# A change to a kernel

A Trainium2 kernel in raw Bass. Each change is traced through the code before it is run; then its result is given, and at the end why.

## The inputs

The reference program's inputs, by name, type and shape:

~~~text
x: float32 [32, 64, 128]
ctx_1024: float32 [32, 64, 128]
mask_Bx1xS2_ik1: int32 [32, 1, 64]
L0_xattn_Wq: float32 [128, 128]
L0_xattn_bq: float32 [128]
L0_xattn_Wk: float32 [128, 128]
L0_xattn_bk: float32 [128]
L0_xattn_Wv: float32 [128, 128]
L0_xattn_bv: float32 [128]
L0_xattn_Wo: float32 [128, 128]
L0_xattn_bo: float32 [128]
L0_ffn_wg: float32 [128, 8]
L0_ffn_w1: float32 [8, 128, 512]
L0_ffn_b1: float32 [8, 512]
L0_ffn_w2: float32 [8, 512, 128]
L0_ffn_b2: float32 [8, 128]
L1_xattn_Wq: float32 [128, 128]
L1_xattn_bq: float32 [128]
L1_xattn_Wk: float32 [128, 128]
L1_xattn_bk: float32 [128]
L1_xattn_Wv: float32 [128, 128]
L1_xattn_bv: float32 [128]
L1_xattn_Wo: float32 [128, 128]
L1_xattn_bo: float32 [128]
L1_xattn_g0: float32 [128]
L1_xattn_beta0: float32 [128]
L1_ffn_W: float32 [32, 128, 128]
L1_ffn_b: float32 [32, 128]
L1_ffn_ids: int32 [8]
L1_ffn_weights: float32 [8]
~~~

## The kernel

This version passes the check below. Parts that the changes do not touch are left out, as marked.

~~~python
from contextlib import ExitStack
import numpy as np
import concourse.bass as bass
from concourse import mybir
F32 = mybir.dt.float32
BF16 = mybir.dt.bfloat16
F16 = mybir.dt.float16
I32 = mybir.dt.int32
ALU = mybir.AluOpType
ACT = mybir.ActivationFunctionType
AX = mybir.AxisListType.X
P = 128
SEQS, LEN, D = 32, 64, 128
TOKENS = SEQS * LEN
TILES = TOKENS // P
PER = 2
GROUPS = TILES // PER
GC = PER * P
NSEQ = PER * P // LEN
TOPK = int(np.log(LEN))
PAD = 68
EXPERTS, HID = 8, 512
HC = HID // P
CAP = -(-2 * TOKENS // EXPERTS)
SLOTS = EXPERTS * CAP
SC = CAP // P
CHUNKS = EXPERTS * SC
PAIRS = 2 * TILES
MARKS = (6, 13, 19)
ACT_FROM, POOL_FROM = 19, 27
STEP = CAP + P
TO_P = 1.5 * 2.0 ** 23 * P
BRIDGE = 5
WARM_UP = 19
HALF = CAP // 2
AHEAD = 5
ADAPTERS, PICKS = 32, 8
EPS = 1e-5
GATE_EPS = 1e-9
SCALE = float(1.0 / np.sqrt(np.float32(D)))
SENTINEL = -3e38
CHOSEN = 3e38
MASKED = -1e9
FOREIGN = -1e30
# ... lines 45 to 65 left out
    before = np.triu(np.ones((P, P)), 1)
# ... lines 67 to 75 left out
    centre = np.eye(P) - 1.0 / D
    return np.concatenate([np.eye(P), fwd, c1, c2, before, count, small, seg.reshape(P, -1), centre],
                          axis=1).astype(np.float32)
def build(nc, x, ctx, mask, Wq0, bq0, Wk0, bk0, Wv0, bv0, Wo0, bo0, wg, w1, b1, w2, b2,
          Wq1, bq1, Wk1, bk1, Wv1, bv1, Wo1, bo1, g0, beta0, WA, bA, ids, weights, consts, out):
    es = ExitStack()
    with es:
        def sb(name, shape, dt=F32):
            return es.enter_context(nc.sbuf_tensor(name, shape, dt))
        def pb(name):
            return es.enter_context(nc.psum_tensor(name, [P, 512], F32))
        def sem(name):
            return es.enter_context(nc.semaphore(name))
        xbuf = nc.dram_tensor("expert_rows_in", [1 + TOKENS, D], F32, kind="Internal").ap()
        ybuf = nc.dram_tensor("expert_rows_out", [SLOTS, D], F32, kind="Internal").ap()
        cst = sb("cst", [P, 8 * P + EXPERTS * 2 * TILES])
        ident = cst[:, 0:128]
# ... lines 93 to 95 left out
        before = cst[:, 512:640]
# ... lines 97 to 104 left out
        centre = cst[:, 896 + 2 * TILES * EXPERTS:1024 + 2 * TILES * EXPERTS]
# ... lines 106 to 114 left out
        wg_s = sb("wg_s", [P, EXPERTS])
# ... lines 116 to 176 left out
        rows36 = sb("rows36", [36, P])
        cols36 = sb("cols36", [P, 36])
# ... lines 179 to 186 left out
        wq1 = sb("wq1", [P, D])
        wk1 = sb("wk1", [P, D])
        wv1 = sb("wv1", [P, D])
        wo1 = sb("wo1", [P, D])
        wT_g = sb("wT_g", [P, 4, D])
        wkT, wvT, woT, wqC = (wT_g[:, i, :] for i in range(4))
        w2c = sb("w2c", [P, 3, D])
        woC, wqk, wk_bq = (w2c[:, i, :] for i in range(3))
        wvb = sb("wvb", [P, 2, D])
        wvo, v_row = wvb[:, 0, :], wvb[:, 1, :]
        spread = sb("spread", [P, 3, P])
        kb2 = sb("kb2", [P, 2])
# ... lines 199 to 229 left out
        ve3 = sb("ve3", [P, GROUPS + 3, 3, PER])
        rstd3 = sb("rstd3", [P, GROUPS + 3, 3, PER])
        x3T_g = sb("x3T_g", [P, GC])
        x3b_g = sb("x3b_g", [P, 2, PER, D])
# ... lines 234 to 236 left out
        bank = [pb(f"bank{i}") for i in range(8)]
# ... lines 238 to 248 left out
        s_w2_in = sem("s_w2_in")
        s_rows_in = sem("s_rows_in")
        s_b2_in = sem("s_b2_in")
        s_l1w_in = sem("s_l1w_in")
        s_vec_in = sem("s_vec_in")
        s_mask_in = sem("s_mask_in")
        s_masked = sem("s_masked")
        s_ad_in = sem("s_ad_in")
        s_zf_out = sem("s_zf_out")
        s_warm = sem("s_warm")
        s_xh2_out = sem("s_xh2_out")
        s_marked = sem("s_marked")
        s_marked_act = sem("s_marked_act")
        s_marked_pool = sem("s_marked_pool")
        s_apart = sem("s_apart")
        s_wgc_ev = sem("s_wgc_ev")
        s_place = sem("s_place")
        s_table = sem("s_table")
        s_row_of = sem("s_row_of")
        s_pset = sem("s_pset")
        s_power = sem("s_power")
        s_bset = sem("s_bset")
        s_bv0_in = sem("s_bv0_in")
        s_bv0_rep = sem("s_bv0_rep")
        s_vo = sem("s_vo")
        s_vo_ev = sem("s_vo_ev")
# ... lines 275 to 286 left out
        s_corr = sem("s_corr")
        s_corr_ev = sem("s_corr_ev")
        s_maxed = sem("s_maxed")
        s_exped = sem("s_exped")
        s_chosen = sem("s_chosen")
        s_sT = sem("s_sT")
        s_sT_ev = sem("s_sT_ev")
        s_spec = sem("s_spec")
        s_sv = sem("s_sv")
# ... lines 296 to 311 left out
        s_wT = sem("s_wT")
        s_wT_ev = sem("s_wT_ev")
        s_w2 = sem("s_w2")
        s_w2_ev = sem("s_w2_ev")
        s_w3 = sem("s_w3")
# ... lines 317 to 319 left out
        s_cT = sem("s_cT")
        s_cT_ev = sem("s_cT_ev")
# ... lines 322 to 362 left out
        def tiles(t, g):
            return t[:, bass.ds(PER * g, PER), :]
        def tokens_of(ap):
            return ap.rearrange("(t b) l d -> (b l) t d", b=2)
        block = es.enter_context(nc.Block())
        LAST = GROUPS - 1
        PARTS = (slice(0, 2), slice(2, 4), slice(4, 8), slice(8, 16))
        def sweep(step, lag):
            for j in range(GROUPS + lag):
                step(j, j)
        def out_bank(k):
            return 6 if k < GROUPS else 0
        def kv_banks(j):
            return ((bank[2], bank[3]), (bank[5], bank[4]), (bank[2], bank[3]), (bank[5], bank[4]),
                    (bank[0], bank[1]), (bank[7], bank[6]), (bank[2], bank[3]), (bank[5], bank[4]))[j]
        def on(k, lag):
            return lag <= k <= LAST + lag
        @block.sync
        def _(sp):
# ... lines 382 to 392 left out
            for w, dst in ((Wq1, wq1), (Wk1, wk1), (Wv1, wv1), (Wo1, wo1)):
                sp.dma_start(dst[:], w).then_inc(s_l1w_in, 16)
            sp.dma_start(rows36[0:32, :], b1.rearrange("e (c h) -> (e c) h", c=HC)).then_inc(s_rows_in, 16)
            for i, b in enumerate((bq1, bk1, bv1, bo1)):
                sp.dma_start(rows36[32 + i:33 + i, :], b.unsqueeze(0)).then_inc(s_rows_in, 16)
            sp.dma_start(wg_s[:], wg).then_inc(s_wg_in, 16)
            sp.dma_start(ids_b[:], ids.partition_broadcast(P)).then_inc(s_ad_in, 16)
            sp.dma_start(w_b[:], weights.partition_broadcast(P)).then_inc(s_ad_in, 16)
# ... lines 401 to 422 left out
            for i in range(2):
                sp.wait_ge(s_out_done[i], 8 * GROUPS)
            sp.wait_ge(s_zf_out, 16)
            sp.wait_ge(s_xh2_out, 16 * GROUPS)
            sp.wait_ge(s_y_out, 16 * EXPERTS)
        @block.gpsimd
        def _(pool):
# ... lines 430 to 440 left out
            def deviation(part):
                cols = PARTS[part]
                pool.wait_ge(s_var1, part + 1)
                pool.tensor_tensor(rstd1[:, cols], ve1[:, cols], power[:, cols], ALU.pow).then_inc(s_rstd1, 1)
# ... lines 445 to 475 left out
            pool.wait_ge(s_zf_out, 16)
            pool.wait_ge(s_xh2_out, 16 * GROUPS)
            for e in range(EXPERTS):
                if e > 1:
                    pool.wait_ge(s_xrT, e)
                for c in range(SC):
                    pool.indirect_dma_start(out=xr_g[:, e % 2, c, :], out_offset=None, in_=xbuf,
                                            in_offset=bass.IndirectOffsetOnAxis(
                                                ap=row_of[:, e * SC + c:e * SC + c + 1], axis=0)
                                            ).then_inc(s_xr_first[c // 2] if e == 0 else s_xr_in[e % 2], 16)
                if e == 1:
                    pool.wait_ge(s_ad_in, 64)
# ... lines 488 to 497 left out
            def gather(t):
                for k in range(2):
                    pool.indirect_dma_start(out=y_all[:, t, k, :], out_offset=None, in_=ybuf,
                                            in_offset=bass.IndirectOffsetOnAxis(
                                                ap=from_slot[:, k, t:t + 1], axis=0)
                                            ).then_inc(g_in[t % len(g_in)], 16)
            def deviations(nth, slot, rows):
                pool.wait_ge(s_var3, nth)
                pool.tensor_tensor(rstd3[:, slot, rows, :], ve3[:, slot, rows, :],
                                   neghalf[:, 0:3 * PER].rearrange("p (n t) -> p n t", n=3)[:, rows, :],
                                   ALU.pow).then_inc(s_rstd3_ok, 1)
# ... lines 509 to 521 left out
        def _(act):
# ... lines 523 to 528 left out
            def normalise(j):
                for t in range(PER):
                    last = act.activation(xh_g[:, t, :], x_all[:, bass.ds(PER * j + t, 1), :].rearrange("p a d -> p (a d)"),
                                          ACT.Identity, bias=nmr1[:, bass.ds(PER * j + t, 1)],
                                          scale=rstd1[:, bass.ds(PER * j + t, 1)])
                last.then_inc(s_xh, 1)
            act.wait_ge(s_nmr1, 1)
            normalise(0)
            def turned_ctx(j):
                act.wait_ge(s_ctxT, j + 1)
                act.activation(tiles(kT_all, j), bank[1 + j % 2][:, 0:GC].rearrange("p (t k) -> p t k", t=PER),
                               ACT.Copy).then_inc(s_ctxT_ev, 1)
            def step(j, k):
                if on(k, 0):
                    act.wait_ge(s_dft, j + 1)
                    if k > 0:
                        act.wait_ge(s_proj, j)
                    act.activation(xcf_g[:].rearrange("p n t f -> p (n t f)"), bank[0][:, :], ACT.Copy
                                   ).then_inc(s_dft_ev, 1)
                if on(k, 2):
                    act.wait_ge(s_sT, j - 1)
                    if k > 2:
                        act.wait_ge(s_spec, j - 2)
                    act.activation(sT_g[:], bank[4][:, 0:GC], ACT.Copy).then_inc(s_sT_ev, 1)
                if on(k, 1):
                    act.wait_ge(s_corr, j)
                    if k > 1:
                        act.wait_ge(s_chosen, j - 1)
                    act.activation(corr_g[:, :, 0:LEN], bank[3][:, 0:GC].rearrange("p (s l) -> p s l", s=NSEQ),
                                   ACT.Copy).then_inc(s_corr_ev, 1)
                if k < LAST:
                    if k in (0, 1, 3):
                        act.wait_ge(s_nmr1, 2 if k == 0 else 3 if k == 1 else 4)
                    normalise(j + 1)
                if on(k, 1):
                    act.wait_ge(s_maxed, j)
                    act.activation(exp_g[:], diff_g[:], ACT.Exp).then_inc(s_exped, 1)
                if on(k, 5):
                    act.wait_ge(s_logit, j - 4)
                    act.activation(tiles(lg_all, j - 5),
                                   bank[7][:, GC:GC + PER * EXPERTS].rearrange("p (t e) -> p t e", t=PER),
                                   ACT.Copy).then_inc(s_logit_ev, 1)
                if on(k, 0):
                    act.wait_ge(s_qv, j + 1)
                    if k > 0:
                        act.wait_ge(s_qk, j)
                    lo, hi = slice(0, P // 2), slice(P // 2, P)
                    q, v = bank[2][:, 0:GC], bank[1][:, 0:GC]
                    act.activation(q_g[:, :, 0, :], q.rearrange("p (t d) -> p t d", t=PER), ACT.Copy)
                    act.activation(q_g[lo, :, 1, :], q[hi].rearrange("p (t d) -> p t d", t=PER), ACT.Copy)
                    act.activation(q_g[hi, :, 1, :], q[lo].rearrange("p (t d) -> p t d", t=PER), ACT.Copy
                                   ).then_inc(s_q_ev, 1)
                    act.wait_ge(s_proj, j + 1)
                    act.activation(v_all[:, bass.ds(PER * j, PER), 0, :], v.rearrange("p (t d) -> p t d", t=PER),
                                   ACT.Copy)
                    act.activation(v_all[lo, bass.ds(PER * j, PER), 1, :], v[hi].rearrange("p (t d) -> p t d", t=PER),
                                   ACT.Copy)
                    act.activation(v_all[hi, bass.ds(PER * j, PER), 1, :], v[lo].rearrange("p (t d) -> p t d", t=PER),
                                   ACT.Copy).then_inc(s_v_ev, 1)
                if k == 1:
                    act.wait_ge(s_wT, 1)
                    act.activation(wT_g[:].rearrange("p n d -> p (n d)"), bank[6][:, :], ACT.Copy).then_inc(s_wT_ev, 1)
                    act.wait_ge(s_cT, 1)
                    act.activation(cols36[:], bank[5][:, 0:36], ACT.Copy).then_inc(s_cT_ev, 1)
                    act.wait_ge(s_cT_ev, 1)
                    for i, c in enumerate((32, 34, 35)):
                        last = act.activation(spread[:, i, :], ident, ACT.Identity, bias=cols36[:, c:c + 1], scale=0.0)
                    last.then_inc(s_wT_ev, 1)
                if k == 2:
                    act.wait_ge(s_w2, 1)
                    act.activation(w2c[:].rearrange("p n d -> p (n d)"), bank[6][:, 0:3 * D], ACT.Copy)
                    act.activation(kb2[:], bank[6][:, 3 * D:3 * D + 2], ACT.Copy, scale=SCALE).then_inc(s_w2_ev, 1)
                if k == 3:
                    act.wait_ge(s_w3, 1)
                    act.activation(wvb[:].rearrange("p n d -> p (n d)"), bank[7][:, 0:2 * D], ACT.Copy)
                    act.activation(wgc[:], bank[7][:, GC:GC + EXPERTS], ACT.Copy).then_inc(s_wgc_ev, 1)
                if on(k, 4):
                    act.wait_ge(s_xT2, j - 3)
                    if k > 4:
                        act.wait_ge(s_logit, j - 4)
                    act.activation(xT2_g[:], bank[7][:, 0:GC], ACT.Copy).then_inc(s_xT2_ev, 1)
                if GROUPS <= k < GROUPS + GROUPS // PER:
                    for i in range(PER):
                        turned_ctx(PER * (k - GROUPS) + i)
            sweep(step, 5)
            def keys_values(j):
                act.wait_ge(s_kv, j + 1)
                kc, vb = kv_banks(j)
                act.activation(tiles(kT_all, j), kc[:, 0:GC].rearrange("p (t k) -> p t k", t=PER),
                               ACT.Identity, bias=kb2[:, 0:1], scale=SCALE)
                act.activation(tiles(penalty, j), kc[:, GC:2 * GC].rearrange("p (t k) -> p t k", t=PER),
                               ACT.Identity, bias=kb2[:, 1:2], scale=SCALE)
                act.activation(vw_all[:, PER * j:PER * j + PER, 0, :],
                               vb[:, 0:GC].rearrange("p (t d) -> p t d", t=PER), ACT.Copy).then_inc(s_kv_act, 1)
            for j in range(2):
                keys_values(j)
            act.wait_ge(s_place, 1)
            for i in range(ACT_FROM, POOL_FROM):
                last = act.activation(apart[:, i - ACT_FROM, :], minus_count[:], ACT.Square,
                                      bias=minus_place[:, i // TILES, i % TILES:i % TILES + 1], scale=-1.0)
            last.then_inc(s_apart, 1)
            act.wait_ge(s_apart, 1)
            for i in range(ACT_FROM, POOL_FROM):
                last = act.activation(hot_place[:, i, :], apart[:, i - ACT_FROM, :], ACT.Relu,
                                      bias=row_id[:, i % TILES:i % TILES + 1], scale=minus_id[:, i % TILES:i % TILES + 1])
            last.then_inc(s_marked_act, 1)
            for j in (2, 4, 6):
# ... lines 636 to 639 left out
            def evict_rows(e):
                act.wait_ge(s_xrT, e + 2)
                act.wait_ge(s_f1, HC * e)
                act.activation(xrT_g[:], bank[5][:, :], ACT.Copy).then_inc(s_xrT_ev, 1)
            def gelu(e, first=False):
                for c in range(HC):
                    act.wait_ge(s_f1, HC * e + c + 1)
                    if not first:
                        act.wait_ge(s_f2, e)
                    act.activation(h_g[:, c, :], bank[1 + c][:, :], ACT.Gelu,
                                   bias=cols36[:, bass.ds(HC * e + c, 1)]).then_inc(s_gelu, 1)
            for i in range(2):
                act.wait_ge(s_xrT, i + 1)
# ... lines 653 to 660 left out
            act.wait_ge(s_aT, 1)
            act.activation(a_mat[:], bank[0][:, 128:256], ACT.Copy).then_inc(s_aT_ev, 1)
            def pair(columns):
                return columns.rearrange("p (t d) -> p t d", t=PER)
            def squared(g):
                act.wait_ge(s_pv, g + 1)
                for t in range(PER):
                    last = act.activation(square_g[:, g % 2, t, :], bank[4 + 2 * (g % 2)][:, 2 * t * D:(2 * t + 1) * D],
                                          ACT.Square, scale=float(D) ** -0.5, accum_out=squares[:, g % 2, t:t + 1])
                last.then_inc(s_squared, 1)
            def turned_x2(g):
                act.wait_ge(s_x2T, g + 1)
                if g > 0:
                    act.wait_ge(s_scr, g)
                act.activation(x2T_g[:], bank[0][:, 0:GC], ACT.Copy).then_inc(s_x2T_ev, 1)
                act.wait_ge(s_off2, g + 1)
                act.activation(tiles(x2b_all, g), pair(bank[2][:, 0:GC]), ACT.Copy).then_inc(s_x2b_ev, 1)
            def turned_x3(g):
                act.wait_ge(s_x3T, g + 1)
                if g > 0:
                    act.wait_ge(s_ad, g)
                act.activation(x3T_g[:], bank[5][:, 0:GC], ACT.Copy).then_inc(s_x3T_ev, 1)
            def exponentials(g):
                act.wait_ge(s_scr_max, g + 1)
                if g > 0:
                    act.wait_ge(s_pT, g)
                for t in range(PER):
                    last = act.activation(p_g[:, t, :], sc_g[:, g % 2, t, :], ACT.Exp, bias=nmax[:, g % 2, t:t + 1],
                                          accum_out=psums[:, g % 2, t:t + 1])
                last.then_inc(s_p_ok, 1)
            def offset_x3(g):
                act.wait_ge(s_off3, g + 1)
                if g > 1:
                    act.wait_ge(s_fin, g - 1)
                act.activation(x3b_g[:, g % 2], pair(bank[2][:, 0:GC]), ACT.Copy).then_inc(s_x3b_ev, 1)
            def turned_p(g):
                act.wait_ge(s_pT, g + 1)
                if g > 0:
                    act.wait_ge(s_pv, g)
                act.activation(pT_g[:], bank[1][:, 0:GC], ACT.Copy).then_inc(s_pT_ev, 1)
            act.activation(warm[:, 0:1], warm[:, 1:2], ACT.Exp)
            for k in range(LAST):
# ... lines 703 to 730 left out
        def _(pe):
# ... lines 732 to 738 left out
            def turn_ctx(j):
                if j == 0:
                    pe.wait_ge(s_v_ev, GROUPS)
                elif j == 1:
                    pe.wait_ge(s_qk, GROUPS)
                else:
                    pe.wait_ge(s_ctxT_ev, j - 1)
                for t in range(PER):
                    last = pe.transpose(bank[1 + j % 2][:, t * P:(t + 1) * P], ctx_all[:, PER * j + t, :], ident)
                last.then_inc(s_ctxT, 1)
            def step(j, k):
                if on(k, 0):
                    pe.wait_ge(s_xh, j + 1)
                    if k in (0, 2):
                        pe.wait_ge(s_ctx_in0 if k == 0 else s_ctx_in1, 16)
                    if k > 0:
                        pe.wait_ge(s_dft_ev, j)
                    for t in range(PER):
                        pe.matmul(bank[0][:, t * P:(t + 1) * P], xh_g[:, t, :], fwd, start=True, stop=True)
                        last = pe.matmul(bank[0][:, GC + t * P:GC + (t + 1) * P], ctx_all[:, PER * j + t, :], fwd,
                                         start=True, stop=True)
                    last.then_inc(s_dft, 1)
                if on(k, 2):
                    pe.wait_ge(s_chosen, j - 1)
                    if k > 2:
                        pe.wait_ge(s_sT_ev, j - 2)
                    for t in range(PER):
                        last = pe.transpose(bank[4][:, t * P:(t + 1) * P],
                                            s_g[:, 2 * t:2 * t + 2, :].rearrange("p s l -> p (s l)"), ident)
                    last.then_inc(s_sT, 1)
                if on(k, 1):
                    pe.wait_ge(s_qk, j)
                    if k > 1:
                        pe.wait_ge(s_corr_ev, j - 1)
                    for t in range(PER):
                        pe.matmul(bank[3][:, t * P:(t + 1) * P], qk_g[:, t, 0, :], c1, start=True, stop=False)
                        last = pe.matmul(bank[3][:, t * P:(t + 1) * P], qk_g[:, t, 1, :], c2, start=False, stop=True)
                    last.then_inc(s_corr, 1)
                if on(k, 3):
                    pe.wait_ge(s_sv, j - 2)
                    if k == 3:
                        pe.wait_ge(s_w2_ev, 1)
                    if k > GROUPS:
                        pe.wait_ge(s_agg, j - 3)
                    elif k > 3:
                        pe.wait_ge(s_x1, j - 3)
                    for t in range(PER):
                        pe.matmul(bank[6][:, t * P:(t + 1) * P], sv_g[:, t, 0, :], c1, start=True, stop=False)
                        last = pe.matmul(bank[6][:, t * P:(t + 1) * P], sv_g[:, t, 1, :], c2, start=False, stop=True)
                    last.then_inc(s_inv, 1)
                if on(k, 2):
                    pe.wait_ge(s_sT_ev, j - 1)
                    if k == 2:
                        pe.wait_ge(s_cT_ev, 1)
                    else:
                        pe.wait_ge(s_sv, j - 2)
                    pe.matmul(bank[5][:, 0:GC], fwd, sT_g[:], start=True, stop=True).then_inc(s_spec, 1)
                if on(k, 5):
                    pe.wait_ge(s_xT2_ev, j - 4)
                    for t in range(PER):
                        last = pe.matmul(bank[7][:, GC + t * EXPERTS:GC + (t + 1) * EXPERTS],
                                         xT2_g[:, t * P:(t + 1) * P], wgc[:], start=True, stop=True)
                    last.then_inc(s_logit, 1)
                if on(k, 0):
                    pe.wait_ge(s_dft_ev, j + 1)
                    if k == 0:
                        pe.wait_ge(s_bset, 1)
                    if k > 0:
                        pe.wait_ge(s_qk, j)
                    pe.matmul(bank[2][:, :].rearrange("p (n t d) -> p n t d", n=2, t=PER), at_dc[:],
                              bias3[:, 0:2 * D].rearrange("p (n d) -> p n d", n=2).unsqueeze(2).to_broadcast(
                                  [P, 2, PER, D]), start=True, stop=False, skip_group_check=True)
                    for n, w in ((0, wq0[:]), (1, wv0k0[:, D:2 * D])):
                        for t in range(PER):
                            last = pe.matmul(bank[2][:, (PER * n + t) * D:(PER * n + t + 1) * D], xcf_g[:, n, t, :], w,
                                             start=False, stop=True, skip_group_check=True)
                    last.then_inc(s_qv, 1)
                    if k > 0:
# ... lines 817 to 824 left out
                if on(k, 4):
                    pe.wait_ge(s_x1, j - 3)
                    if k == 4:
                        pe.wait_ge(s_wgc_ev, 1)
                    else:
                        pe.wait_ge(s_logit_ev, j - 4)
                    for t in range(PER):
                        last = pe.transpose(bank[7][:, t * P:(t + 1) * P], x1_all[:, PER * (j - 4) + t, :], ident)
                    last.then_inc(s_xT2, 1)
                if on(k, 3):
                    pe.wait_ge(s_agg, j - 2)
                    if k == GROUPS:
                        pe.wait_ge(s_dft_ev, GROUPS)
                    elif k > GROUPS:
                        pe.wait_ge(s_x1, j - 3)
                    for t in range(PER):
                        last = pe.matmul(bank[out_bank(k)][:, GC + t * D:GC + (t + 1) * D],
                                         agg_g[:, 2 * t:2 * t + 2, :].rearrange("p s l -> p (s l)"), wo0[:],
                                         start=True, stop=True)
                    last.then_inc(s_outp, 1)
                if k == 1:
                    pe.wait_ge(s_l1w_in, 64)
                    for i, w in enumerate((wk1, wv1, wo1)):
                        pe.transpose(bank[6][:, i * D:(i + 1) * D], w[:], ident)
                    pe.matmul(bank[6][:, 3 * D:4 * D], wq1[:], centre, start=True, stop=True).then_inc(s_wT, 1)
                    pe.wait_ge(s_rows_in, 80)
                    pe.transpose(bank[5][:, 0:36], rows36[:], ident[0:36, 0:36]).then_inc(s_cT, 1)
                if k == 2:
                    pe.wait_ge(s_wT_ev, 2)
                    pe.matmul(bank[6][:, 0:D], woT, centre, start=True, stop=True)
                    pe.matmul(bank[6][:, D:2 * D], wkT, wqC, start=True, stop=True)
                    pe.matmul(bank[6][:, 2 * D:3 * D], wkT, spread[:, 0, :], start=True, stop=True)
                    pe.matmul(bank[6][:, 3 * D:3 * D + 1], wqC, cols36[:, 33:34], start=True, stop=True)
                    pe.matmul(bank[6][:, 3 * D + 1:3 * D + 2], spread[:, 0, :], cols36[:, 33:34], start=True, stop=True
                              ).then_inc(s_w2, 1)
                if k == 3:
                    pe.wait_ge(s_vo_ev, 1)
                    pe.matmul(bank[7][:, 0:D], wvT, woC, start=True, stop=True)
                    pe.matmul(bank[7][:, D:2 * D], spread[:, 1, :], woC, start=True, stop=False)
                    pe.matmul(bank[7][:, D:2 * D], spread[:, 2, :], centre, start=False, stop=True)
                    pe.wait_ge(s_wg_in, 16)
                    pe.matmul(bank[7][:, GC:GC + EXPERTS], centre, wg_s[:], start=True, stop=True).then_inc(s_w3, 1)
                if GROUPS <= k < GROUPS + GROUPS // PER:
                    for i in range(PER):
                        turn_ctx(PER * (k - GROUPS) + i)
            sweep(step, 5)
            pe.wait_ge(s_ctxT_ev, GROUPS)
            pe.wait_ge(s_sv, GROUPS)
            pe.wait_ge(s_corr_ev, GROUPS)
            def keys_values(j):
                kc, vb = kv_banks(j)
                pe.matmul(kc[:, 0:GC], wqk, tiles(kT_all, j), start=True, stop=True)
                pe.matmul(kc[:, GC:2 * GC], wk_bq, tiles(kT_all, j), start=True, stop=True)
                for t in range(PER):
                    last = pe.matmul(vb[:, t * D:(t + 1) * D], kT_all[:, PER * j + t, :], wvo, start=True, stop=True)
                last.then_inc(s_kv, 1)
            keys_values(0)
            pe.wait_ge(s_onehot, 1)
            pe.wait_ge(s_logit_ev, GROUPS)
            ranks = bank[7][:, 0:PAIRS * EXPERTS]
            pe.matmul(ranks, before16[:], hot[:].rearrange("p e k t -> p (e k t)"), start=True, stop=False)
            pe.matmul(ranks, ones16[:], running[:].rearrange("p e k t -> p (e k t)"),
                      start=False, stop=True).then_inc(s_counted, 1)
            keys_values(1)
            pe.wait_ge(s_kv_act, 1)
# ... lines 890 to 894 left out
            keys_values(5)
            def table(pairs, begin=False, end=False):
                for i in pairs:
                    last = pe.matmul(bank[6][:, 4 * D - CHUNKS:4 * D], hot_place[:, i, :], hot_chunk[:, i, :],
                                     start=(begin and i == pairs[0]), stop=(end and i == pairs[-1]))
                return last
# ... lines 901 to 914 left out
            def turn_rows(e, half, nth):
                pe.wait_ge(s_xr_in[half], 16 * SC * nth)
                pe.wait_ge(s_xrT_ev, e + 1)
                for c in range(SC):
                    last = pe.transpose(bank[5][:, c * P:(c + 1) * P], xr_g[:, half, c, :], ident)
                last.then_inc(s_xrT, 1)
            def first_half_turned(i):
                pe.wait_ge(s_xr_first[i], 16 * SC // 2)
                for c in range(SC // 2):
                    last = pe.transpose(bank[5 * i][:, c * P:(c + 1) * P], xr_g[:, 0, i * SC // 2 + c, :], ident)
                last.then_inc(s_xrT, 1)
            def first_half_layer(i):
                pe.wait_ge(s_xrT_ev, i + 1)
                for c in range(HC):
                    last = pe.matmul(bank[1 + c][:, i * HALF:(i + 1) * HALF], w1_g[:, c * P:(c + 1) * P],
                                     xrT_g[:, i * HALF:(i + 1) * HALF], start=True, stop=True)
                    if i == 1:
                        last.then_inc(s_f1, 1)
            def expert(e, next_half=None, nth=None, first=False):
                if not first:
                    pe.wait_ge(s_xrT_ev, e + 2)
# ... lines 936 to 970 left out
            pe.wait_ge(s_abg, 16)
            pe.transpose(bank[0][:, 128:256], a_sum[:], ident).then_inc(s_aT, 1)
            both = bank[2][:, 0:GC].rearrange("p (t d) -> p t d", t=PER)
            def scores(g):
# ... lines 975 to 985 left out
                pe.matmul(both, at_all[:], bias3[:, 2 * D:3 * D].unsqueeze(1).to_broadcast([P, PER, D]),
                          start=False, stop=True).then_inc(s_off2, 1)
                pe.wait_ge(s_x2T_ev, g + 1)
                if g > 0:
# ... lines 990 to 994 left out
            def turn_x3(g):
                pe.wait_ge(s_x3, g + 1)
                if g > 0:
                    pe.wait_ge(s_x3T_ev, g)
                for t in range(PER):
                    last = pe.transpose(bank[5][:, t * P:(t + 1) * P], x_all[:, PER * g + t, :], ident)
                last.then_inc(s_x3T, 1)
            def offset_x3(g):
                pe.wait_ge(s_x2b_ev, min(g + 4, GROUPS))
                if g > LAST - 3:
                    pe.wait_ge(s_x3b_ev, g)
                pe.matmul(both, ident, tiles(x_all, g), start=True, stop=False)
                pe.matmul(both, w_rep[:], b_sel[:].unsqueeze(1).to_broadcast([P, PER, D]),
                          start=False, stop=True).then_inc(s_off3, 1)
            def turn_p(g):
                pe.wait_ge(s_p_ok, g + 1)
                if g > 0:
                    pe.wait_ge(s_pT_ev, g)
                for t in range(PER):
                    last = pe.transpose(bank[1][:, t * P:(t + 1) * P], p_g[:, t, :], ident)
                last.then_inc(s_pT, 1)
            def adapter(g):
                pe.wait_ge(s_x3T_ev, g + 1)
                if g > 0:
                    pe.wait_ge(s_fin, g)
                for t in range(PER):
                    last = pe.matmul(bank[3][:, t * D:(t + 1) * D], x3T_g[:, t * P:(t + 1) * P], a_mat[:],
                                     start=True, stop=True)
                last.then_inc(s_ad, 1)
            def weighted(g):
                pe.wait_ge(s_pT_ev, g + 1)
                if g > 1:
                    pe.wait_ge(s_x3, g - 1)
                for t in range(PER):
                    last = pe.matmul(bank[4 + 2 * (g % 2)][:, 2 * t * D:2 * (t + 1) * D], pT_g[:, t * P:(t + 1) * P],
                                     vw_all[:, PER * g + t, :, :].rearrange("p n d -> p (n d)"),
                                     start=True, stop=True)
                last.then_inc(s_pv, 1)
# ... lines 1033 to 1061 left out
        def _(v):
# ... lines 1063 to 1071 left out
            def statistics(part):
                v.wait_ge((s_x_in0, s_x_in0, s_x_in1, s_x_in2)[part], 16)
                v.nop(nofuse=True)
                cols = PARTS[part]
                for t in range(cols.start, cols.stop):
                    v.bn_stats(st1[:, t, :], x_all[:, t, :])
                v.drain()
                for t in range(cols.start, cols.stop):
                    v.bn_aggr(mv1[:, t, :], st1[:, t, :])
                v.drain()
                v.tensor_scalar(ve1[:, cols], mv1[:, cols, 1], EPS, None, ALU.add).then_inc(s_var1, 1)
            def mean_over_deviation(part):
                cols = PARTS[part]
                v.wait_ge(s_rstd1, part + 1)
                v.scalar_tensor_tensor(out=nmr1[:, cols], in0=mv1[:, cols, 0], scalar=-1.0, in1=rstd1[:, cols],
                                       op0=ALU.mult, op1=ALU.mult).then_inc(s_nmr1, 1)
# ... lines 1088 to 1112 left out
            def rank_logits(j):
                v.wait_ge(s_logit_ev, j + 1)
                for t in range(PER):
                    v.max(ranked[:, PER * j + t, :], lg_all[:, PER * j + t, :])
                v.drain()
                for t in range(PER):
                    v.max_index(chosen[:, PER * j + t, :], ranked[:, PER * j + t, :], lg_all[:, PER * j + t, :])
            def step(j, k):
                def aggregate():
                    if on(k, 3):
                        v.wait_ge(s_inv, j - 2)
                        if k > 3:
                            v.wait_ge(s_outp, j - 3)
                        rs = rs_all[:, bass.ds(j - 3, 1), :].rearrange("p a s -> p (a s)").unsqueeze(2)
                        v.tensor_tensor(agg_g[:], bank[6][:, 0:GC].rearrange("p (s l) -> p s l", s=NSEQ),
                                        rs.to_broadcast([P, NSEQ, LEN]), ALU.mult).then_inc(s_agg, 1)
                if on(k, 1):
                    v.wait_ge(s_corr_ev, j)
                    v.nop(nofuse=True)
                    for q in range(NSEQ):
# ... lines 1133 to 1181 left out
                if k == 0:
                    mean_over_deviation(2)
                    statistics(3)
                    v.wait_ge(s_bv0_in, 32)
                    v.tensor_scalar(bvo_rep[:], ident, 0.0, bv0_c[:], ALU.mult, ALU.add).then_inc(s_bv0_rep, 1)
                if k == 2:
                    v.wait_ge(s_ad_in, 64)
# ... lines 1189 to 1207 left out
            def one_hots(cols):
                n = cols.stop - cols.start
                v.tensor_tensor(hot[:, :, :, cols],
                                picks[:, :, cols].unsqueeze(1).to_broadcast([P, EXPERTS, 2, n]),
                                expert_id.unsqueeze(2).unsqueeze(3).to_broadcast([P, EXPERTS, 2, n]), ALU.is_equal)
# ... lines 1213 to 1246 left out
            v.tensor_tensor(spread_lg[:], ranked[:], ranked[:, :, 0:1].to_broadcast([P, TILES, EXPERTS]), ALU.subtract)
            v.wait_ge(s_rstd2_ok, GROUPS)
            v.drain()
            v.tensor_tensor(spread_lg[:], spread_lg[:], rstd2[:].unsqueeze(2).to_broadcast([P, TILES, EXPERTS]),
# ... lines 1251 to 1256 left out
            for j in (3, 5, 7):
# ... lines 1258 to 1263 left out
                v.tensor_copy(vw_all[:, PER * j:PER * j + PER, 0, :],
                              vb[:, 0:GC].rearrange("p (t d) -> p t d", t=PER)).then_inc(s_kv_dve, 1)
            def first_layer(e, first=False):
                if not first:
                    v.wait_ge(s_f1, HC * e)
                v.tensor_copy(w1_g[:], w1_all[:, bass.ds(e, 1), :].rearrange("p a h -> p (a h)")).then_inc(s_w1c, 1)
# ... lines 1270 to 1330 left out
            def expert_out(e):
                v.wait_ge(s_f2, e + 1)
                if e > 0:
                    v.wait_ge(s_y_out, 16 * e)
                v.tensor_tensor(y_g[:], bank[6][:, :].rearrange("p (s d) -> p s d", s=SC),
                                b2_b[:, e:e + 1, :].to_broadcast([P, SC, D]), ALU.add).then_inc(s_y, 1)
# ... lines 1337 to 1341 left out
            def gated_rows(g):
                for k in range(2):
                    for t in range(PER):
                        i = PER * g + t
                        if k == 0:
                            v.wait_ge(g_in[i % len(g_in)], 32 * (i // len(g_in) + 1))
                        last = v.scalar_tensor_tensor(out=x1_all[:, i, :], in0=y_all[:, i, k, :],
                                                      scalar=gate[:, k, i:i + 1],
                                                      in1=x1_all[:, i, :], op0=ALU.mult, op1=ALU.add)
                    if k == 0:
                        v.drain()
                last.then_inc(s_x2, 1)
            def scaled_scores(g):
                v.wait_ge(s_scr, g + 1)
                if g > 1:
                    v.wait_ge(s_p_ok, g - 1)
                for t in range(PER):
                    last = v.scalar_tensor_tensor(out=sc_g[:, g % 2, t, :], in0=bank[7][:, t * P:(t + 1) * P],
                                                  scalar=rstd3[:, g, 0, t:t + 1], in1=penalty[:, PER * g + t, :],
                                                  op0=ALU.mult, op1=ALU.add)
                last.then_inc(s_scr_read, 1)
            def peak(g):
                v.tensor_reduce(nmax[:, g % 2, :], sc_g[:, g % 2], AX, ALU.max, negate=True).then_inc(s_scr_max, 1)
            def attended(g):
                v.wait_ge(s_x2b_ev, g + 1)
                for t in range(PER):
                    last = v.scalar_tensor_tensor(out=x_all[:, PER * g + t, :],
                                                  in0=bank[4 + 2 * (g % 2)][:, (2 * t + 1) * D:2 * (t + 1) * D],
                                                  scalar=rstd3[:, g + 2, 1, t:t + 1], in1=x2b_all[:, PER * g + t, :],
                                                  op0=ALU.mult, op1=ALU.add)
                last.then_inc(s_x3, 1)
            def sums_x2(g):
                for t in range(PER):
                    v.bn_stats(st3[:, 2, t, :], x1_all[:, PER * g + t, :])
            def sums_x3(g):
                for t in range(PER):
                    v.bn_stats(st3[:, g % 2, t, :], x_all[:, PER * g + t, :])
            def moments(n):
                for t in range(PER):
                    v.bn_aggr(mv3[:, n, t, :], st3[:, n, t, :])
            def scaled_eps(g):
                v.wait_ge(s_p_ok, g + 1)
                v.scalar_tensor_tensor(out=eps3[:], in0=psums[:, g % 2, :], scalar=EPS, in1=psums[:, g % 2, :],
                                       op0=ALU.mult, op1=ALU.mult)
            def variance_x2(g):
                return v.tensor_scalar(ve3[:, g, 0, :], mv3[:, 2, :, 1], EPS, None, ALU.add)
            def variance_attended(g):
                v.wait_ge(s_squared, g + 1)
                return v.tensor_tensor(ve3[:, g + 2, 1, :], squares[:, g % 2, :], eps3[:], ALU.add)
            def variance_x3(g):
                return v.tensor_scalar(ve3[:, g + 3, 2, :], mv3[:, g % 2, :, 1], EPS, None, ALU.add)
            def finished(g):
                v.wait_ge(s_ad, g + 1)
                v.wait_ge(s_x3b_ev, g + 1)
                if g > 1:
                    v.wait_ge(s_out_done[g % 2], 16 * (g // 2))
                for t in range(PER):
                    last = v.scalar_tensor_tensor(out=fin_g[:, g % 2, t, :], in0=bank[3][:, t * D:(t + 1) * D],
                                                  scalar=rstd3[:, g + 3, 2, t:t + 1], in1=x3b_g[:, g % 2, t, :],
                                                  op0=ALU.mult, op1=ALU.add)
                last.then_inc(s_fin, 1)
# ... lines 1403 to 1486 left out
_INS = ["x", "ctx_1024", "mask_Bx1xS2_ik1", "L0_xattn_Wq", "L0_xattn_bq", "L0_xattn_Wk", "L0_xattn_bk",
# ... lines 1488 to 1491 left out
def kernel(**inputs):
# ... lines 1493 to 1497 left out
    for name, a in data:
        a = np.ascontiguousarray(a)
        arrays[f"in_{name}"] = a
        args.append(nc.dram_tensor(f"in_{name}", a.shape, mybir.dt.from_np(a.dtype), kind="ExternalInput").ap())
    args.append(nc.dram_tensor("out_0", (SEQS, LEN, D), F32, kind="ExternalOutput").ap())
# ... lines 1503 to 1506 left out
~~~

## The check

Each version is built for the chip and then run in the instruction-level simulator with its race detector on. The run must end, and the outputs must be finite and agree with the reference within bounds. A version can fail by a data race, a semaphore race, a deadlock, NaN or inf, wrong values, a read of memory that it has not written, or a refusal by the build. The simulator fills memory that was never written with NaN and refuses most reads of bytes that still belong to an earlier tile. The race detector takes semaphore waits and drains, with what follows from them, as order. Queue order serves between TensorE's matmuls and transposes, except in the row-tile case below; on another engine it does not order a compute instruction's write after an earlier compute instruction's read, whatever the distance. It also counts as data races, when nothing orders them, two engines on one PSUM bank and 32-partition quadrant, reads included; two matmuls from different row tiles of one tiling mode into one bank and quadrant; and two Pool instructions in which different Q7 cores both read or both write the same 16 partitions, the cores being counted from each operand's start partition. A wait on an engine's compute instruction covers its earlier compute instructions. Most reads of SBUF or PSUM bytes last written under another tensor's name are refused, padding included.

## Change 1, to the kernel above

~~~diff
--- before.py
+++ after.py
@@ -261,7 +261,9 @@
         s_marked_act = sem("s_marked_act")
         s_marked_pool = sem("s_marked_pool")
         s_apart = sem("s_apart")
+        s_wgc = sem("s_wgc")
         s_wgc_ev = sem("s_wgc_ev")
+        s_w3_ev = sem("s_w3_ev")
         s_place = sem("s_place")
         s_table = sem("s_table")
         s_row_of = sem("s_row_of")
@@ -563,6 +565,17 @@
                 if on(k, 1):
                     act.wait_ge(s_maxed, j)
                     act.activation(exp_g[:], diff_g[:], ACT.Exp).then_inc(s_exped, 1)
+                if k == 1:
+                    act.wait_ge(s_cT, 1)
+                    act.activation(cols36[:], bank[6][:, 0:36], ACT.Copy).then_inc(s_cT_ev, 1)
+                if k == 2:
+                    act.wait_ge(s_wT, 1)
+                    act.activation(wT_g[:].rearrange("p n d -> p (n d)"), bank[6][:, :], ACT.Copy).then_inc(s_wT_ev, 1)
+                if k == 4:
+                    act.wait_ge(s_cT_ev, 1)
+                    for i, c in enumerate((32, 34, 35)):
+                        last = act.activation(spread[:, i, :], ident, ACT.Identity, bias=cols36[:, c:c + 1], scale=0.0)
+                    last.then_inc(s_wT_ev, 1)
                 if on(k, 5):
                     act.wait_ge(s_logit, j - 4)
                     act.activation(tiles(lg_all, j - 5),
@@ -585,22 +598,8 @@
                                    ACT.Copy)
                     act.activation(v_all[hi, bass.ds(PER * j, PER), 1, :], v[lo].rearrange("p (t d) -> p t d", t=PER),
                                    ACT.Copy).then_inc(s_v_ev, 1)
-                if k == 1:
-                    act.wait_ge(s_wT, 1)
-                    act.activation(wT_g[:].rearrange("p n d -> p (n d)"), bank[6][:, :], ACT.Copy).then_inc(s_wT_ev, 1)
-                    act.wait_ge(s_cT, 1)
-                    act.activation(cols36[:], bank[5][:, 0:36], ACT.Copy).then_inc(s_cT_ev, 1)
-                    act.wait_ge(s_cT_ev, 1)
-                    for i, c in enumerate((32, 34, 35)):
-                        last = act.activation(spread[:, i, :], ident, ACT.Identity, bias=cols36[:, c:c + 1], scale=0.0)
-                    last.then_inc(s_wT_ev, 1)
-                if k == 2:
-                    act.wait_ge(s_w2, 1)
-                    act.activation(w2c[:].rearrange("p n d -> p (n d)"), bank[6][:, 0:3 * D], ACT.Copy)
-                    act.activation(kb2[:], bank[6][:, 3 * D:3 * D + 2], ACT.Copy, scale=SCALE).then_inc(s_w2_ev, 1)
                 if k == 3:
-                    act.wait_ge(s_w3, 1)
-                    act.activation(wvb[:].rearrange("p n d -> p (n d)"), bank[7][:, 0:2 * D], ACT.Copy)
+                    act.wait_ge(s_wgc, 1)
                     act.activation(wgc[:], bank[7][:, GC:GC + EXPERTS], ACT.Copy).then_inc(s_wgc_ev, 1)
                 if on(k, 4):
                     act.wait_ge(s_xT2, j - 3)
@@ -610,6 +609,14 @@
                 if GROUPS <= k < GROUPS + GROUPS // PER:
                     for i in range(PER):
                         turned_ctx(PER * (k - GROUPS) + i)
+                if k == GROUPS:
+                    act.wait_ge(s_w2, 1)
+                    act.activation(w2c[:].rearrange("p n d -> p (n d)"), bank[3][:, 0:3 * D], ACT.Copy)
+                    act.activation(kb2[:], bank[3][:, 3 * D:3 * D + 2], ACT.Copy, scale=SCALE).then_inc(s_w2_ev, 1)
+                if k == GROUPS + 1:
+                    act.wait_ge(s_w3, 1)
+                    act.activation(wvb[:].rearrange("p n d -> p (n d)"), bank[4][:, GC:GC + 2 * D], ACT.Copy
+                                   ).then_inc(s_w3_ev, 1)
             sweep(step, 5)
             def keys_values(j):
                 act.wait_ge(s_kv, j + 1)
@@ -758,6 +765,12 @@
                         last = pe.matmul(bank[0][:, GC + t * P:GC + (t + 1) * P], ctx_all[:, PER * j + t, :], fwd,
                                          start=True, stop=True)
                     last.then_inc(s_dft, 1)
+                if k == 2:
+                    pe.wait_ge(s_l1w_in, 64)
+                    pe.wait_ge(s_cT_ev, 1)
+                    for i, w in enumerate((wk1, wv1, wo1)):
+                        pe.transpose(bank[6][:, i * D:(i + 1) * D], w[:], ident)
+                    pe.matmul(bank[6][:, 3 * D:4 * D], wq1[:], centre, start=True, stop=True).then_inc(s_wT, 1)
                 if on(k, 2):
                     pe.wait_ge(s_chosen, j - 1)
                     if k > 2:
@@ -777,7 +790,7 @@
                 if on(k, 3):
                     pe.wait_ge(s_sv, j - 2)
                     if k == 3:
-                        pe.wait_ge(s_w2_ev, 1)
+                        pe.wait_ge(s_wT_ev, 1)
                     if k > GROUPS:
                         pe.wait_ge(s_agg, j - 3)
                     elif k > 3:
@@ -788,9 +801,7 @@
                     last.then_inc(s_inv, 1)
                 if on(k, 2):
                     pe.wait_ge(s_sT_ev, j - 1)
-                    if k == 2:
-                        pe.wait_ge(s_cT_ev, 1)
-                    else:
+                    if k > 2:
                         pe.wait_ge(s_sv, j - 2)
                     pe.matmul(bank[5][:, 0:GC], fwd, sT_g[:], start=True, stop=True).then_inc(s_spec, 1)
                 if on(k, 5):
@@ -799,6 +810,21 @@
                         last = pe.matmul(bank[7][:, GC + t * EXPERTS:GC + (t + 1) * EXPERTS],
                                          xT2_g[:, t * P:(t + 1) * P], wgc[:], start=True, stop=True)
                     last.then_inc(s_logit, 1)
+                if k == GROUPS:
+                    pe.wait_ge(s_corr_ev, GROUPS)
+                    pe.wait_ge(s_wT_ev, 2)
+                    pe.matmul(bank[3][:, 0:D], woT, centre, start=True, stop=True)
+                    pe.matmul(bank[3][:, D:2 * D], wkT, wqC, start=True, stop=True)
+                    pe.matmul(bank[3][:, 2 * D:3 * D], wkT, spread[:, 0, :], start=True, stop=True)
+                    pe.matmul(bank[3][:, 3 * D:3 * D + 1], wqC, cols36[:, 33:34], start=True, stop=True)
+                    pe.matmul(bank[3][:, 3 * D + 1:3 * D + 2], spread[:, 0, :], cols36[:, 33:34], start=True, stop=True
+                              ).then_inc(s_w2, 1)
+                if k == GROUPS + 1:
+                    pe.wait_ge(s_w2_ev, 1)
+                    pe.wait_ge(s_sT_ev, GROUPS)
+                    pe.matmul(bank[4][:, GC:GC + D], wvT, woC, start=True, stop=True)
+                    pe.matmul(bank[4][:, GC + D:GC + 2 * D], spread[:, 1, :], woC, start=True, stop=False)
+                    pe.matmul(bank[4][:, GC + D:GC + 2 * D], spread[:, 2, :], centre, start=False, stop=True).then_inc(s_w3, 1)
                 if on(k, 0):
                     pe.wait_ge(s_dft_ev, j + 1)
                     if k == 0:
@@ -843,34 +869,19 @@
                                          start=True, stop=True)
                     last.then_inc(s_outp, 1)
                 if k == 1:
-                    pe.wait_ge(s_l1w_in, 64)
-                    for i, w in enumerate((wk1, wv1, wo1)):
-                        pe.transpose(bank[6][:, i * D:(i + 1) * D], w[:], ident)
-                    pe.matmul(bank[6][:, 3 * D:4 * D], wq1[:], centre, start=True, stop=True).then_inc(s_wT, 1)
                     pe.wait_ge(s_rows_in, 80)
-                    pe.transpose(bank[5][:, 0:36], rows36[:], ident[0:36, 0:36]).then_inc(s_cT, 1)
-                if k == 2:
-                    pe.wait_ge(s_wT_ev, 2)
-                    pe.matmul(bank[6][:, 0:D], woT, centre, start=True, stop=True)
-                    pe.matmul(bank[6][:, D:2 * D], wkT, wqC, start=True, stop=True)
-                    pe.matmul(bank[6][:, 2 * D:3 * D], wkT, spread[:, 0, :], start=True, stop=True)
-                    pe.matmul(bank[6][:, 3 * D:3 * D + 1], wqC, cols36[:, 33:34], start=True, stop=True)
-                    pe.matmul(bank[6][:, 3 * D + 1:3 * D + 2], spread[:, 0, :], cols36[:, 33:34], start=True, stop=True
-                              ).then_inc(s_w2, 1)
+                    pe.transpose(bank[6][:, 0:36], rows36[:], ident[0:36, 0:36]).then_inc(s_cT, 1)
                 if k == 3:
                     pe.wait_ge(s_vo_ev, 1)
-                    pe.matmul(bank[7][:, 0:D], wvT, woC, start=True, stop=True)
-                    pe.matmul(bank[7][:, D:2 * D], spread[:, 1, :], woC, start=True, stop=False)
-                    pe.matmul(bank[7][:, D:2 * D], spread[:, 2, :], centre, start=False, stop=True)
                     pe.wait_ge(s_wg_in, 16)
-                    pe.matmul(bank[7][:, GC:GC + EXPERTS], centre, wg_s[:], start=True, stop=True).then_inc(s_w3, 1)
+                    pe.matmul(bank[7][:, GC:GC + EXPERTS], centre, wg_s[:], start=True, stop=True).then_inc(s_wgc, 1)
                 if GROUPS <= k < GROUPS + GROUPS // PER:
                     for i in range(PER):
                         turn_ctx(PER * (k - GROUPS) + i)
             sweep(step, 5)
             pe.wait_ge(s_ctxT_ev, GROUPS)
             pe.wait_ge(s_sv, GROUPS)
-            pe.wait_ge(s_corr_ev, GROUPS)
+            pe.wait_ge(s_w3_ev, 1)
             def keys_values(j):
                 kc, vb = kv_banks(j)
                 pe.matmul(kc[:, 0:GC], wqk, tiles(kT_all, j), start=True, stop=True)
~~~

### Trace

**Step 1. The hunks in order.**
1. Semaphores: `s_wgc` and `s_w3_ev` are added.
2. ACT, mid-step: k=1 copies `bank[6][:, 0:36]` to `cols36` (`s_cT_ev`). k=2 copies `bank[6]` to `wT_g` (`s_wT_ev`=1). k=4 writes `spread` (`s_wT_ev`=2).
3. ACT, late in step: the old k=1, k=2 and `wvb` blocks go, and k=3 waits on `s_wgc` and writes only `wgc`.
4. ACT, end of step: k=8 copies `w2c` and `kb2` from bank 3; k=9 copies `wvb` from `bank[4][:, 256:512]` (`s_w3_ev`).
5. PE k=2: three transposes and one matmul into bank 6, after `s_cT_ev` 1.
6. PE k=3: `inv` waits on `s_wT_ev` 1 instead of `s_w2_ev`.
7. PE `spec`: the k=2 wait on `s_cT_ev` goes.
8. PE k=8: w2 into bank 3. PE k=9: w3 into bank 4, columns 256 to 511.
9. PE end of step: the cT transpose moves from bank 5 to bank 6, and k=3 keeps only the wgc matmul.
10. After the sweep, `s_corr_ev` is replaced by `s_w3_ev`.

**Step 2. k=1: can ACT's earlier wait on `s_cT` block PE?** ACT now waits before its q and v copies of step 1. PE reaches cT after dft (`s_xh` 2 and `s_dft_ev` 1, both from ACT step 0), corr (`s_qk` 1, fed by `s_q_ev` 1 of step 0) and qv (`s_dft_ev` 2, at the start of ACT step 1). ACT's own earlier waits in step 1 are `s_corr` 1, which precedes qv on PE, and `s_maxed` 1, fed by `s_corr_ev` 1. Part of PE's step between qv and cT is left out (the proj lines under `if k > 0:`). Printed ACT code takes `s_proj` 2 later in step 1, and nothing printed makes proj need that step's q or v copy. No printed cycle appears.

**Step 3. Bank 6 ownership, k=1 to 3.** The cT transpose writes columns 0 to 35 on all 128 partitions, and ACT reads them and raises `s_cT_ev`. At k=2 PE takes `pe.wait_ge(s_cT_ev, 1)` before rewriting the bank. ACT reads all 512 columns, filled by three 128-column transposes and the `wq1` matmul, then raises `s_wT_ev` to 1. At k=3 `inv` waits on that value; `outp` comes later in the queue. DVE's first printed read of bank 6 needs `s_inv` 1. Thus no two engines share the bank unordered in the printed lines.

**Step 4. k=2 liveness.** PE waits on `s_cT_ev` 1, which ACT raises in step 1. ACT's step-2 wait on `s_wT` follows sT, corr and exp. PE issues the wT block before sT and corr, so neither waits on the later ACT copy. DVE's `s_maxed` 2 follows `s_corr_ev` 2, which ACT raises before the wT wait. Closed.

**Step 5. Is `spec` at k=2 still ordered in bank 5?** The removed wait protected ACT's `cols36` read of bank 5, and that read now uses bank 6. The remaining `pe.wait_ge(s_sT_ev, j - 1)`, value 1, is an ACT event of step 2, after everything ACT did in step 1. Later trips keep the `s_sv` wait: k=3 waits for 1 and k=9 for 7.

**Step 6. `spread` and `s_wT_ev` counts.** Increments are 1 at k=2 and 2 at k=4, both on ACT. The k=3 wait needs 1 and the k=8 wait needs 2, so no other increment can satisfy either. `cols36` is complete before the spread copies by `act.wait_ge(s_cT_ev, 1)`. The value-2 wait also covers PE's later read of `cols36[:, 33:34]`.

**Step 7. k=8, bank 3.** The last corr is k=8, j=8, issued earlier in the same PE step. `pe.wait_ge(s_corr_ev, GROUPS)` is met by ACT's step-8 corr copy, which precedes ACT's wait on `s_w2`. The matmuls fill columns 0 to 383, 384 and 385; ACT reads 0 to 383 and 384 to 385, so nothing unwritten is read. Each matmul starts and stops its own columns; clearing has_written bits leaves data alone, as the Trainium skill's PSUM page says. ACT waits on w2 after `turned_ctx(0)` and `turned_ctx(1)`, and PE issues those turns later in step 8, needing `s_v_ev` 8 and `s_qk` 8. No turn waits on `s_w2_ev`.

**Step 8. k=9, bank 4.** The last sT transpose is at k=9. Its ACT read raises `s_sT_ev` to 8, and PE waits for 8 both in `spec` and before w3. `s_w2_ev` 1 was raised at the end of ACT step 8, before that sT copy, so this wait cannot stall against it. The first product takes columns 256 to 383. The second starts on 384 to 511 and the third accumulates there with `start=False`; nothing between them clears the bits, so the sum holds. ACT reads all 256 columns into the 2 × 128 `wvb`. Destinations remain SBUF and matmul outputs remain PSUM, one bank each.

**Step 9. The k=3 remnant.** The wgc matmul writes `bank[7][:, 256:264]` after `s_vo_ev` 1, and ACT reads exactly those columns after `s_wgc` 1. PE's k=4 xT2 waits on `s_wgc_ev` 1. Columns 0 to 255, no longer written by w3, are filled by xT2 before their printed read.

**Step 10. After the sweep.** `keys_values(0)` uses bank 2 (`s_ctxT_ev` 8) and bank 3. The dropped `s_corr_ev` 8 is implied: PE already took it at k=8, and `s_w3_ev` covers ACT's bank 3 reads too. `keys_values(1)` uses bank 5 (`s_sv` 8) and bank 4, whose `wvb` read raised `s_w3_ev`. `wqk`, `wk_bq` and `wvo` are all written by then. ACT's `kb2` read follows `s_kv`, hence this wait.

**Step 11. Who else reads `wvb`?** Formerly `wvb` was written just before `wgc`, so `s_wgc_ev` covered both. Now `s_wgc_ev` comes at k=3 and `wvb` at k=9. Would a reader of `v_row` relying on `s_wgc_ev` be exposed? No printed line reads `v_row`; the likely places, `split_biases` and `side_work`, are left out. A reader behind `s_logit_ev` 8 (ACT step 12) or any `s_kv` value would be safe. The printed lines do not settle this, so it remains a risk rather than a finding.

**Step 12. Weighing.** The printed banks, counts and waits are consistent, and no cycle was found. The riskiest visible new access is w3 into bank 4 beside the sT tile, closed by `pe.wait_ge(s_sT_ev, GROUPS)`. The remaining doubt is an unseen `v_row` reader, which would be a data race if it relied on `s_wgc_ev`. The forecast is a pass.

Verdict before the run: it passes the check (chance of passing: 69 in 100).

### Result

The version passed the check. It also gave the right result on a Trainium2 chip.

## Why change 1 passed

A near version failed with a data race:

~~~text
PsumBankConflict: PSUM bank conflict (core 0): DVE READ(bank7) and the earlier PE WRITE(bank7) both use PSUM bank 7, partitions 0-31, and nothing orders them: the earlier instruction is PE instruction #55 and engine DVE is only synchronized with PE instructions through #46.
Prior Instruction I-1109 :  PE Matmult wait:S[s_rows_in]>=80 out=[dt.float32@bank7_set+400:[[512, 128], [1, 36]]] in=[dt.float32@cst_set:[[1280, 36], [1, 36]], dt.float32@rows36_set:[[128, 36], [1, 128]]] start_tensor_calc=True stop_tensor_calc=True is_transpose=True tile_size=(64, 128) tile_position=(0, 0)  update:S[s_cT]++1
[cut]
~~~

From that version to this one:

~~~diff
--- before.py
+++ after.py
@@ -566,10 +566,10 @@
                     act.wait_ge(s_maxed, j)
                     act.activation(exp_g[:], diff_g[:], ACT.Exp).then_inc(s_exped, 1)
+                if k == 1:
+                    act.wait_ge(s_cT, 1)
+                    act.activation(cols36[:], bank[6][:, 0:36], ACT.Copy).then_inc(s_cT_ev, 1)
                 if k == 2:
                     act.wait_ge(s_wT, 1)
                     act.activation(wT_g[:].rearrange("p n d -> p (n d)"), bank[6][:, :], ACT.Copy).then_inc(s_wT_ev, 1)
-                if k == 3:
-                    act.wait_ge(s_cT, 1)
-                    act.activation(cols36[:], bank[7][:, 400:436], ACT.Copy).then_inc(s_cT_ev, 1)
                 if k == 4:
                     act.wait_ge(s_cT_ev, 1)
@@ -768,9 +768,8 @@
                 if k == 2:
                     pe.wait_ge(s_l1w_in, 64)
+                    pe.wait_ge(s_cT_ev, 1)
                     for i, w in enumerate((wk1, wv1, wo1)):
                         pe.transpose(bank[6][:, i * D:(i + 1) * D], w[:], ident)
                     pe.matmul(bank[6][:, 3 * D:4 * D], wq1[:], centre, start=True, stop=True).then_inc(s_wT, 1)
-                    pe.wait_ge(s_rows_in, 80)
-                    pe.transpose(bank[7][:, 400:436], rows36[:], ident[0:36, 0:36]).then_inc(s_cT, 1)
                 if on(k, 2):
                     pe.wait_ge(s_chosen, j - 1)
@@ -823,4 +822,5 @@
                 if k == GROUPS + 1:
                     pe.wait_ge(s_w2_ev, 1)
+                    pe.wait_ge(s_sT_ev, GROUPS)
                     pe.matmul(bank[4][:, GC:GC + D], wvT, woC, start=True, stop=True)
                     pe.matmul(bank[4][:, GC + D:GC + 2 * D], spread[:, 1, :], woC, start=True, stop=False)
@@ -869,4 +869,7 @@
                                          start=True, stop=True)
                     last.then_inc(s_outp, 1)
+                if k == 1:
+                    pe.wait_ge(s_rows_in, 80)
+                    pe.transpose(bank[6][:, 0:36], rows36[:], ident[0:36, 0:36]).then_inc(s_cT, 1)
                 if k == 3:
                     pe.wait_ge(s_vo_ev, 1)
~~~

The easiest place to break was the cT transpose, because its output needs a bank that no other engine is using. Here it goes to `bank[6][:, 0:36]` at k=1. In the printed lines nothing else uses bank 6 then: PE's next write to it is the k=2 block, held by `pe.wait_ge(s_cT_ev, 1)` until ACT has read the columns, and DVE first reads the bank after `s_inv`.

The near version wrote the same transpose to `bank[7][:, 400:436]` at k=2. Its message names that write, PE instruction #55, against a DVE read of bank 7, with DVE synchronized with PE only through #46. Different columns do not help: the check counts two engines on one bank and 32-partition quadrant, reads included, and the Trainium skill's PSUM page says such a pair collides on the chip even at disjoint columns. The DVE instruction is cut from the message; it is likely the vo product's read, which `s_vo_ev` seems to report, in lines left out. In the passing version the printed bank 7 writes start at k=3 behind `pe.wait_ge(s_vo_ev, 1)`.

The other added line, `pe.wait_ge(s_sT_ev, GROUPS)`, orders ACT's bank 4 read before w3; `spec` already takes that wait earlier in the same PE step, so the message does not concern it.

The trace in hindsight. The forecast was right. Step 3 decided it: bank 6 passes from cT to wT to `inv` behind `s_cT_ev` 1 and `s_wT_ev` 1. Step 9 quoted the other guard, `s_vo_ev` 1 before the wgc matmul, without saying that it keeps bank 7 from an earlier user.

Step 2's list of ACT's earlier waits in step 1 is incomplete: it leaves out `s_dft` 2, `s_proj` 1 and `s_nmr1` 3, none of which needs cT in the printed lines, so its conclusion stands. Recounted: `s_wT_ev` reaches 1 at k=2 and 2 at k=4, `s_sT_ev` reaches 8 in step 9, `s_corr_ev` 8 in step 8, and `s_logit_ev` 8 in step 12.

Step 2 rested partly on left-out proj lines, and step 11 on unseen readers of `v_row`. The pass settles both for the simulator: no deadlock and no reported race. The correct chip result proves no ordering by itself.

To carry over. When a small product is moved to another PSUM bank, list every engine still using that bank at that trip, reads included, and find the wait that orders each before the new write; disjoint columns do not separate them.
